# Vector-engine group loop split into a first trip and a loop over the rest, with the tensor-engine waits at group boundaries revised

A Trainium2 kernel in raw Bass, reviewed for correctness before it was run.

## The reference

~~~python
import numpy as np
import jax
import jax.numpy as jnp
def _softmax(x, axis=-1):
    return jax.nn.softmax(x, axis=axis)
def _gelu(x):
    return jax.nn.gelu(x, approximate=True)
def _silu(x):
    return jax.nn.silu(x)
def _sigmoid(x):
    return jax.nn.sigmoid(x)
def _layernorm(x, axis=-1, eps=1e-05):
    m = jnp.mean(x, axis=axis, keepdims=True)
    v = jnp.var(x, axis=axis, keepdims=True)
    return (x - m) / jnp.sqrt(v + eps)
def _scatter_add(tgt, idx, src, axis=0):
    return tgt.at[idx].add(src)
def _segment_sum(src, seg, n):
    return jax.ops.segment_sum(src, seg, n)
kernel_name = 'mk_flamingo_gated_d1_seqx_r2_b80310'
def setup_inputs(seed: int=0):
    np.random.seed(seed)
    _w = jnp.asarray
    def _rec_inputs():
        import jax
        import jax.numpy as jnp
        _rk = jax.random.key(seed)
        x = 7.22e-05 + 1 * jax.random.normal(jax.random.fold_in(_rk, 1), (4, 2048, 512), jnp.float32)
        _lenS = 2048 - jax.random.randint(jax.random.fold_in(_rk, 7), (4,), 0, max(1, 2048 // 4) + 1, jnp.int32)
        _lenS2 = 77 - jax.random.randint(jax.random.fold_in(_rk, 8), (4,), 0, max(1, 77 // 4) + 1, jnp.int32)
        _ctx_1024P = jax.random.normal(jax.random.fold_in(_rk, 11), (4, 16, 512), jnp.float32)
        _ctx_1024c = jax.random.dirichlet(jax.random.fold_in(_rk, 511), 0.3 * jnp.ones((16,), jnp.float32), (4, 77))
        _ctx_1024t = jnp.einsum('bsk,bkd->bsd', _ctx_1024c, _ctx_1024P)
        _ctx_1024t = _ctx_1024t * jax.lax.rsqrt(jnp.mean(jnp.square(_ctx_1024t)) + 1e-12) * 0.953939
        ctx_1024 = 4.13588e-05 + 0.999923 * (_ctx_1024t + 0.3 * jax.random.normal(jax.random.fold_in(_rk, 611), (4, 77, 512), jnp.float32))
        _validS = jnp.arange(2048)[None, :] < _lenS[:, None]
        _validS2 = jnp.arange(77)[None, :] < _lenS2[:, None]
        _causal = jnp.tril(jnp.ones((2048, 2048), dtype=bool))
        mask_Bx1x1xS2_ik0 = jnp.where(jnp.broadcast_to(_validS2[:, None, None, :], (4, 1, 1, 77)), 0, 1).astype(jnp.int32)
        _g = jax.random.normal(jax.random.fold_in(_rk, 9001), (2, 1), jnp.float32)
        _g = jnp.sign(_g) * jnp.maximum(jnp.abs(_g), 1.0) + (_g == 0) * 1.0
        g_xattn = _g[0]
        g_ffn = _g[1]
        return (x, ctx_1024, mask_Bx1x1xS2_ik0, g_xattn, g_ffn)
    x, ctx_1024, mask_Bx1x1xS2_ik0, g_xattn, g_ffn = _rec_inputs()
    def _L0_xattn_setup():
        import jax, jax.numpy as jnp
        import numpy as np
        D_MODEL = 512
        NHEADS = 16
        D_K = D_MODEL // NHEADS
        B, S = (4, 1024)
        NEG = -1000000000000.0
        key = jax.random.key(seed)
        ks = jax.random.split(key, 8)
        scale = 1.0 / np.sqrt(D_MODEL)
        return {'query': jax.random.normal(ks[0], (B, S, D_MODEL), jnp.float32), 'key': jax.random.normal(ks[1], (B, S, D_MODEL), jnp.float32), 'value': jax.random.normal(ks[2], (B, S, D_MODEL), jnp.float32), 'mask': jax.random.randint(ks[3], (B, 1, 1, S), 0, 2, jnp.int32), 'Wq': jax.random.normal(ks[4], (D_MODEL, D_MODEL), jnp.float32) * scale, 'Wk': jax.random.normal(ks[5], (D_MODEL, D_MODEL), jnp.float32) * scale, 'Wv': jax.random.normal(ks[6], (D_MODEL, D_MODEL), jnp.float32) * scale, 'Wo': jax.random.normal(ks[7], (D_MODEL, D_MODEL), jnp.float32) * scale}
    _L0_xattn_all = _L0_xattn_setup()
    _L0_xattn_in = {k: v for k, v in _L0_xattn_all.items() if k in ('Wq', 'Wk', 'Wv', 'Wo')}
    del _L0_xattn_all
    def _L0_ffn_setup():
        import jax, jax.numpy as jnp
        import numpy as np
        HIDDEN = 512
        INNER = 2048
        def _weight_quant(w):
            scale = 1.0 / jnp.clip(jnp.mean(jnp.abs(w)), 1e-05)
            wq = jnp.clip(jnp.round(w * scale), -1.0, 1.0) / scale
            return w + jax.lax.stop_gradient(wq - w)
        def _act_quant(x):
            scale = 127.0 / jnp.clip(jnp.max(jnp.abs(x), axis=-1, keepdims=True), 1e-05)
            xq = jnp.clip(jnp.round(x * scale), -128.0, 127.0) / scale
            return x + jax.lax.stop_gradient(xq - x)
        def _bitlinear(x, w):
            return jnp.einsum('bsi,oi->bso', _act_quant(x), _weight_quant(w))
        key = jax.random.key(seed)
        k0, k1, k2, k3 = jax.random.split(key, 4)
        x = jax.random.normal(k0, (4, 1024, HIDDEN), dtype=jnp.float32)
        w_gate = jax.random.normal(k1, (INNER, HIDDEN), dtype=jnp.float32) / np.sqrt(HIDDEN)
        w_up = jax.random.normal(k2, (INNER, HIDDEN), dtype=jnp.float32) / np.sqrt(HIDDEN)
        w_down = jax.random.normal(k3, (HIDDEN, INNER), dtype=jnp.float32) / np.sqrt(INNER)
        return {'x': x, 'w_gate': w_gate, 'w_up': w_up, 'w_down': w_down}
    _L0_ffn_all = _L0_ffn_setup()
    _L0_ffn_in = {k: v for k, v in _L0_ffn_all.items() if k in ('w_gate', 'w_up', 'w_down')}
    del _L0_ffn_all
    return {'x': x, 'ctx_1024': ctx_1024, 'mask_Bx1x1xS2_ik0': mask_Bx1x1xS2_ik0, 'g_xattn': g_xattn, 'g_ffn': g_ffn, 'L0_xattn_Wq': _L0_xattn_in['Wq'], 'L0_xattn_Wk': _L0_xattn_in['Wk'], 'L0_xattn_Wv': _L0_xattn_in['Wv'], 'L0_xattn_Wo': _L0_xattn_in['Wo'], 'L0_ffn_w_gate': _L0_ffn_in['w_gate'], 'L0_ffn_w_up': _L0_ffn_in['w_up'], 'L0_ffn_w_down': _L0_ffn_in['w_down']}
def reference(x, ctx_1024, mask_Bx1x1xS2_ik0, g_xattn, g_ffn, L0_xattn_Wq, L0_xattn_Wk, L0_xattn_Wv, L0_xattn_Wo, L0_ffn_w_gate, L0_ffn_w_up, L0_ffn_w_down):
    import jax
    import jax.numpy as jnp
    def _L0_xattn_ref(query, key, value, mask, Wq, Wk, Wv, Wo):
        import jax, jax.numpy as jnp
        import numpy as np
        D_MODEL = 512
        NHEADS = 16
        D_K = D_MODEL // NHEADS
        B, S = (4, 1024)
        NEG = -1000000000000.0
        b = query.shape[0]
        def split_heads(x, W):
            y = jnp.einsum('bsd,ed->bse', x, W)
            return y.reshape(b, -1, NHEADS, D_K).transpose(0, 2, 1, 3)
        q = split_heads(query, Wq)
        k = split_heads(key, Wk)
        v = split_heads(value, Wv)
        scores = jnp.einsum('bhqd,bhkd->bhqk', q, k) / jnp.sqrt(jnp.float32(D_K))
        scores = jnp.where(mask == 0, jnp.float32(NEG), scores)
        weights = jax.nn.softmax(scores, axis=-1)
        out = jnp.einsum('bhqk,bhkd->bhqd', weights, v)
        out = out.transpose(0, 2, 1, 3).reshape(b, -1, D_MODEL)
        out = jnp.einsum('bsd,ed->bse', out, Wo)
        return out
    def _L0_ffn_ref(x, w_gate, w_up, w_down):
        import jax, jax.numpy as jnp
        import numpy as np
        HIDDEN = 512
        INNER = 2048
        def _weight_quant(w):
            scale = 1.0 / jnp.clip(jnp.mean(jnp.abs(w)), 1e-05)
            wq = jnp.clip(jnp.round(w * scale), -1.0, 1.0) / scale
            return w + jax.lax.stop_gradient(wq - w)
        def _act_quant(x):
            scale = 127.0 / jnp.clip(jnp.max(jnp.abs(x), axis=-1, keepdims=True), 1e-05)
            xq = jnp.clip(jnp.round(x * scale), -128.0, 127.0) / scale
            return x + jax.lax.stop_gradient(xq - x)
        def _bitlinear(x, w):
            return jnp.einsum('bsi,oi->bso', _act_quant(x), _weight_quant(w))
        gate = jax.nn.silu(_bitlinear(x, w_gate))
        up = _bitlinear(x, w_up)
        return _bitlinear(gate * up, w_down)
    x = x + jnp.tanh(g_xattn[0]) * _L0_xattn_ref(_layernorm(x, axis=-1), ctx_1024, ctx_1024, mask_Bx1x1xS2_ik0, L0_xattn_Wq, L0_xattn_Wk, L0_xattn_Wv, L0_xattn_Wo)
    x = x + jnp.tanh(g_ffn[0]) * _L0_ffn_ref(_layernorm(x, axis=-1), L0_ffn_w_gate, L0_ffn_w_up, L0_ffn_w_down)
    return x
_drawn_inputs = setup_inputs
def setup_inputs(seed=0):
    import zlib
    import numpy as np
    out = dict(_drawn_inputs(seed))
    spreads = {}
    factors = {}
    for name, (base, spread) in spreads.items():
        noise = np.random.default_rng([zlib.crc32(name.encode()), seed]).standard_normal(out[name].shape)
        drawn = base * np.exp(spread * noise) if base else spread * noise
        out[name] = jnp.asarray(drawn.astype(out[name].dtype))
    for name, factor in factors.items():
        out[name] = (out[name] * factor).astype(out[name].dtype)
    return out
~~~

## The kernel before

This version passed the check below.

Parts that the change does not touch are left out, as marked.

~~~python
import concourse.bass as bass
from concourse import mybir
from contextlib import ExitStack
B, S, DM = 4, 2048, 512
NK = 77
NH, DH = 16, 32
FF = 2048
P = 128
GT = 512
TT = GT // P
NG = B * S // GT
GPB = S // GT
KC = DM // P
HC = P // DH
SROWS = HC * NK
PJ = 3
PR = -(-SROWS // PJ)
SPAD = PR * PJ
VC = P + HC
FN = FF // GT
FK = FF // P
MAGIC = 1.5 * 2.0 ** 23
EPS = 1e-5
QSHIFT = 2.0 ** -9
TOP = 2.0 ** 14
def gated_cross_attention_and_ternary_ffn(nc, x, ctx4, mask_keys, mask_cols, mask_rows, gates, wqT, wkT, wvT, woT,
                                          wgT, wuT, wdT, ident_c, sel_c, tmask_c, bmask_c, out):
    f32, f16, bf16 = mybir.dt.float32, mybir.dt.float16, mybir.dt.bfloat16
    f8, i32 = mybir.dt.float8e4, mybir.dt.int32
    ALU, ACT, AX = mybir.AluOpType, mybir.ActivationFunctionType, mybir.AxisListType
    from concourse import bass_isa
    RADD, RMAX = bass_isa.ReduceOp.add, bass_isa.ReduceOp.max
    x_v = x.rearrange("b s d -> (b s) d").rearrange("(g t p) d -> g p t d", t=TT, p=P)
    out_v = out.rearrange("b s d -> (b s) d").rearrange("(g t p) d -> g p t d", t=TT, p=P)
    ctx = ExitStack()
    with ctx:
        def sb(name, shape, dt):
            return ctx.enter_context(nc.sbuf_tensor(name, shape, dt))
        def sem(name):
            return ctx.enter_context(nc.semaphore(name))
        wq_hi, wq_lo = sb("wq_hi", [P, KC, DM], f16), sb("wq_lo", [P, KC, DM], f16)
        wo_hi, wo_lo = sb("wo_hi", [P, KC, DM], f16), sb("wo_lo", [P, KC, DM], f16)
        k_hi, k_lo = sb("k_hi", [P, B, KC, SPAD], f16), sb("k_lo", [P, B, KC, SPAD], f16)
        v_hi = sb("v_hi", [PR, B, KC, PJ, VC], f16)
        v_lo = sb("v_lo", [PR, B, KC, PJ, P], f16)
        tern = [sb(n, [P, 4 * FF], f8) for n in ("tern_gate", "tern_up", "tern_down")]
        ident = sb("ident", [P, P], f32)
        ident16 = sb("ident16", [P, P], bf16)
        sel = sb("sel", [P, KC, SPAD], bf16)
        tmask = sb("tmask", [P, TT], f32)
        con = sb("con", [P, 32], f32)
        xbig = sb("xbig", [P, 3 * TT * DM], f32)
        xs = xbig[:, 0:2 * TT * DM].rearrange("p (u t d) -> p u t d", u=2, t=TT)
        x2 = xbig[:, 2 * TT * DM:].rearrange("p (t d) -> p t d", t=TT)
        xn = sb("xn", [P, 2, DM], f32)
# ... lines 56 to 82 left out
        AMAX, AQ, SQ, CG, KAP, HMX, HCL, HAQ, HRC, HSC, HOUT = range(11)
        hmx = sb("hmx", [P, 2, FN], f32)
        lnc = sb("lnc", [P, 3, TT], f32)
        pb = [ctx.enter_context(nc.psum_tensor(f"bank{i}", [P, 512], f32)) for i in range(8)]
        consts_in, wq_in, wk_in, wv_in, ctx_in = (sem(n) for n in ("consts_in", "wq_in", "wk_in", "wv_in", "ctx_in"))
        tern_in, x_in, stored = sem("tern_in"), sem("x_in"), [sem(f"stored{t}") for t in range(TT)]
        vp_in = sem("vp_in")
        dve_step, act_step, pool_step = sem("dve_step"), sem("act_step"), sem("pool_step")
# ... lines 91 to 102 left out
        aT_mm, aT_hi_ready, aT_lo_ready, wo_mm, x2_ready = (
            sem(n) for n in ("aT_mm", "aT_hi_ready", "aT_lo_ready", "wo_mm", "x2_ready"))
        ln2_stats, ln2_rstd, ln2_amax, ln2_scale, ffn_scalars, z_ready, z_norm, xqT_mm, xqT_ready = (
            sem(n) for n in ("ln2_stats", "ln2_rstd", "ln2_amax", "ln2_scale", "ffn_scalars", "z_ready", "z_norm",
                             "xqT_mm", "xqT_ready"))
        gu_mm, tanh_ready, silu_ready, hmul_ready, hmax_ready, hscale_ready, hq_ready, hT_mm, hT_ready = (
            sem(n) for n in ("gu_mm", "tanh_ready", "silu_ready", "hmul_ready", "hmax_ready", "hscale_ready",
                             "hq_ready", "hT_mm", "hT_ready"))
        down_mm, out_ready = sem("down_mm"), sem("out_ready")
        (GX, GF, WQM, WOM, KM, VM, S_WQ, S_WO, S_K, S_V, I_WQ, I_WO, I_K, I_V, ESC, YSC, M_G, M_U, M_D, R_G, R_U, R_D,
         CG0, KAP0, OUT0, ACC) = range(26)
        def c(i, n=1, rows=P):
            return con[0:rows, i:i + n]
        wk32, wv32, wq32, wo32 = (region[:, i * FF:(i + 1) * FF].rearrange("p (k n) -> p k n", k=KC) for i in range(4))
# ... lines 117 to 142 left out
        RS = 6 + 6 * TT + TT
        DS = TT + 1 + 2 * KC + 4 * TT + TT * (FN + 5)
        block = ctx.enter_context(nc.Block())
        @block.sync
        def _(sp):
            for dst, src in ((ident[:, :], ident_c), (tmask[:, :], tmask_c), (bmask[:, :, :], bmask_c),
                             (mi_cols, mask_cols), (mi_keys, mask_keys), (mi_rows, mask_rows), (c(GX, 2), gates), (sel32, sel_c)):
# ... lines 150 to 160 left out
            for g in range(2):
                if g:
                    sp.wait_ge(x_in, 16 * g)
                sp.dma_start(xs[:, g, :, :], x_v[g]).then_inc(x_in, 16)
            for i, w in enumerate((wgT, wuT, wdT)):
                if i:
                    sp.wait_ge(tern_ready, i)
                sp.dma_start(region[:, :], w).then_inc(tern_in, 16)
            def store(g):
                for t in range(TT):
                    sp.wait_ge(out_ready, g * TT + (t + 1))
                    sp.dma_start(out_v[bass.ds(g, 1), :, t, :].rearrange("g p d -> (g p) d"), x2[:, t, :]).then_inc(stored[t], 16)
            with sp.Fori(0, NG - 2) as g:
                sp.wait_ge(x2_ready, g * TT + TT)
                sp.wait_ge(x_in, g * 16 + 32)
                sp.dma_start(xs[:, bass.ds(g % 2, 1), :, :].rearrange("p u t d -> p (u t) d"),
                             x_v[bass.ds(g + 2, 1)].rearrange("g p t d -> (g p) t d")).then_inc(x_in, 16)
                store(g)
            with sp.Fori(NG - 2, NG) as g:
                store(g)
            for t in range(TT):
                sp.wait_ge(stored[t], 16 * NG)
        @block.gpsimd
        def _(pool):
            n_step = [0]
            def link(ins):
                n_step[0] += 1
                ins.then_inc(pool_step, 1)
# ... lines 189 to 193 left out
            pool.wait_ge(kmax_ready, 1)
            nc.gpsimd.partition_all_reduce(c(KM), c(KM), P, RMAX).then_inc(kmax_all, 1)
            pool.wait_ge(vmax_ready, 1)
            nc.gpsimd.partition_all_reduce(c(VM), c(VM), P, RMAX).then_inc(vmax_all, 1)
            pool.wait_ge(wmax_ready, 2)
            nc.gpsimd.partition_all_reduce(c(WQM, 2), c(WQM, 2), P, RMAX).then_inc(wmax_all, 1)
            for i in range(3):
                pool.wait_ge(wsum_ready, i + 1)
                nc.gpsimd.partition_all_reduce(c(M_G + i), c(M_G + i), P, RADD).then_inc(wsum_all, 1)
            with pool.Fori(0, NG) as g:
                pool.wait_ge(ln1_stats, g + 1)
                ve, y, t1, t2 = (rs1[:, i, :] for i in range(4))
                s1 = [0]
                def step1(ins):
                    s1[0] += 1
                    ins.then_inc(rstd_step, 1)
                    pool.wait_ge(rstd_step, g * RS + s1[0])
                def newton(ve, y, t1, t2, var, last):
                    n = ve.shape[1]
                    eps, neg_half, three_halves = (lnc[:, i, 0:n] for i in range(3))
# ... lines 214 to 230 left out
        @block.scalar
        def _(act):
            n_step = [0]
            def link(ins):
                n_step[0] += 1
                ins.then_inc(act_step, 1)
# ... lines 237 to 241 left out
            for i in range(3):
                act.wait_ge(wclip_ready, i + 1)
                nc.scalar.activation(tern[i][:, :], region[:, :], ACT.Copy, bias=-MAGIC, saturate=False).then_inc(tern_ready, 1)
            def a_hi(act, g, cc):
                act.wait_ge(aT_mm, g * KC + (cc + 1))
                nc.scalar.activation(aT_hi[:, cc, :], pb[4][:, :], ACT.Copy).then_inc(aT_hi_ready, 1)
            with act.Fori(0, NG) as g:
# ... lines 249 to 255 left out
                for cc in range(KC):
                    for j in range(PJ):
# ... lines 258 to 262 left out
                        nc.scalar.activation(p32[0:PR, j, :], pb[5 + j][0:PR, :], ACT.Exp, scale=c(ESC, rows=PR)).then_inc(exp_ready, 1)
                        if j == 0 and cc >= 2:
                            act.wait_ge(pv_mm, g * (KC * 2) + 2 * (cc - 1))
                        nc.scalar.activation(p_hi[0:PR, cc % 2, j, :], pb[5 + j][0:PR, :], ACT.Exp, scale=c(ESC, rows=PR)).then_inc(p_hi_ready, 1)
                a_hi(act, g, KC - 1)
                for t in range(TT):
                    act.wait_ge(xqT_mm, g * TT + (t + 1))
                    nc.scalar.activation(xqT[:, :, t * P:(t + 1) * P], pb[4 + t][:, :].rearrange("p (c n) -> p c n", c=KC),
                                         ACT.Copy, bias=-MAGIC).then_inc(xqT_ready, 1)
                for t in range(TT + 1):
                    if t < TT:
                        act.wait_ge(ffn_scalars, g * (2 * TT) + (2 * t + 2))
                    for n in range(FN):
                        if t < TT:
                            act.wait_ge(gu_mm, g * (TT * FN) + (t * FN + n + 1))
                            if n == 0 and t >= 2:
                                act.wait_ge(hT_mm, g * (TT * FN) + (t - 1) * FN)
                            nc.scalar.activation(h[:, t % 2, n * GT:(n + 1) * GT], pb[2 * (n % 2)][:, :], ACT.Tanh,
                                                 scale=fs[:, t, CG:CG + 1]).then_inc(tanh_ready, 1)
                        if t and n == 1:
                            u = t - 1
                            act.wait_ge(hscale_ready, g * TT + (u + 1))
                            nc.scalar.activation(h[:, u % 2, :], h[:, u % 2, :], ACT.Copy, bias=MAGIC,
                                                 scale=fs[:, u, HSC:HSC + 1]).then_inc(hq_ready, 1)
                    if t:
                        for n in range(FN):
                            act.wait_ge(hT_mm, g * (TT * FN) + (u * FN + n + 1))
                            if n == 0 and u >= 2:
                                act.wait_ge(down_mm, g * TT + (u - 1))
                            nc.scalar.activation(hT[:, u % 2, 4 * n:4 * n + 4, :], pb[n][:, :].rearrange("p (c n) -> p c n", c=KC),
                                                 ACT.Copy, bias=-MAGIC).then_inc(hT_ready, 1)
        @block.vector
        def _(dve):
            n_step = [0]
            V = nc.vector
            def link(ins):
                n_step[0] += 1
                ins.then_inc(dve_step, 1)
                dve.wait_ge(dve_step, n_step[0])
            def power_scale(mx, s, inv):
                link(V.tensor_scalar(mx, mx, 1e-20, None, ALU.max))
                link(V.tensor_scalar(mx.bitcast(i32), mx.bitcast(i32), 0x7F800000, None, ALU.bitwise_and))
                link(V.reciprocal(s, mx))
# ... lines 306 to 309 left out
            link(V.tensor_scalar(keep_cols, mi_cols, 0, None, ALU.not_equal))
            link(V.tensor_scalar(drop_cols, keep_cols, -1.0, 1.0, ALU.mult, ALU.add))
            link(V.tensor_reduce(kn, keep_cols.rearrange("p (b n) -> p b n", b=B), AX.X, ALU.add))
            link(V.tensor_scalar(none_kept, kn, 0.0, None, ALU.is_equal))
            link(V.tensor_scalar(kn, kn, 1.0, None, ALU.max))
            link(V.reciprocal(kn, kn))
            link(V.tensor_scalar(w_keys, mi_keys, 0, None, ALU.not_equal))
            link(V.tensor_tensor(w_keys, w_keys, none_kept[0:NK, :], ALU.add))
            link(V.tensor_scalar(w_rows, mi_rows, 0, None, ALU.not_equal))
            link(V.tensor_tensor(w_rows.rearrange("p (j b) -> p j b", j=PJ), w_rows.rearrange("p (j b) -> p j b", j=PJ),
                                 none_kept[0:PR, :].unsqueeze(1).to_broadcast([PR, PJ, B]), ALU.add))
            keep4 = keep_cols.rearrange("p (b n) -> p b n", b=B)
            drop4 = drop_cols.rearrange("p (b n) -> p b n", b=B)
            for cc in range(KC):
                dve.wait_ge(k_mm, cc + 1)
                src = pb[cc][:, 0:B * NK].rearrange("p (b n) -> p b n", b=B)
                link(V.tensor_tensor(kt32[:, cc], src, keep4, ALU.mult))
                link(V.tensor_reduce(ksum[:, 0:B], kt32[:, cc], AX.X, ALU.add))
                link(V.tensor_tensor(ksum[:, 0:B], ksum[:, 0:B], kn, ALU.mult))
                for b in range(B):
                    link(V.scalar_tensor_tensor(kt32[:, cc, b], drop4[:, b], ksum[:, b:b + 1], kt32[:, cc, b], ALU.mult, ALU.add))
            kflat = xT[:, 0:KC * B * NK]
            V.tensor_reduce(c(KM), kflat, AX.X, ALU.max, apply_absolute_value=True).then_inc(kmax_ready, 1)
            dve.wait_ge(kmax_all, 1)
            power_scale(c(KM), c(S_K), c(I_K))
# ... lines 335 to 343 left out
            for b in range(B):
                dve.wait_ge(v_mm, b + 1)
                link(V.tensor_scalar(v32[:, b, :], pb[4 + b][0:NK, :], w_keys[:, b:b + 1], None, ALU.mult))
            V.tensor_reduce(c(VM, rows=NK), aT[0:NK, :], AX.X, ALU.max, apply_absolute_value=True).then_inc(vmax_ready, 1)
            dve.wait_ge(vmax_all, 1)
            power_scale(c(VM), c(S_V), c(I_V))
# ... lines 350 to 355 left out
            dve.wait_ge(wq_in, 32)
            V.tensor_reduce(c(WQM), wq32, AX.XY, ALU.max, apply_absolute_value=True).then_inc(wmax_ready, 1)
            V.tensor_reduce(c(WOM), wo32, AX.XY, ALU.max, apply_absolute_value=True).then_inc(wmax_ready, 1)
            dve.wait_ge(wmax_all, 1)
            power_scale(c(WQM), c(S_WQ), c(I_WQ))
# ... lines 361 to 374 left out
                    link(V.tensor_tensor(v_hi[:, b, cc, :, 0:P], vhi_p[:, :, b, cols], bmask[:, :, 0:P], ALU.mult))
                    link(V.tensor_tensor(v_lo[:, b, cc, :, :], vlo_p[:, :, b, cols], bmask[:, :, 0:P], ALU.mult))
                    for j in range(PJ):
                        link(V.tensor_scalar(v_hi[:, b, cc, j, P:VC], bmask[:, j, P:VC], w_rows[:, j * B + b:j * B + b + 1], None, ALU.mult))
            V.tensor_copy(sel[:, :, :], sel32).then_inc(attn_ready, 1)
            dve.wait_ge(attn_ready, 1)
            for i in range(3):
                dve.wait_ge(tern_in, 16 * (i + 1))
                link(V.tensor_reduce(rs1[:, :, :].rearrange("p a b -> p (a b)"), region[:, :].rearrange("p (a n) -> p a n", a=16), AX.X, ALU.add,
                                     apply_absolute_value=True))
                V.tensor_reduce(c(M_G + i), rs1[:, :, :], AX.XY, ALU.add).then_inc(wsum_ready, 1)
                dve.wait_ge(wsum_all, i + 1)
                link(V.tensor_scalar(c(M_G + i), c(M_G + i), 1.0 / (DM * FF), EPS, ALU.mult, ALU.max))
                link(V.reciprocal(c(R_G + i), c(M_G + i)))
                link(V.tensor_scalar(region[:, :], region[:, :], c(R_G + i), 1.0, ALU.mult, ALU.min))
                V.tensor_scalar(region[:, :], region[:, :], -1.0, MAGIC, ALU.max, ALU.add).then_inc(wclip_ready, 1)
            link(V.tensor_scalar(c(CG0), c(M_G), 0.5, None, ALU.mult))
            link(V.tensor_tensor(c(KAP0), c(CG0), c(M_U), ALU.mult))
            link(V.tensor_tensor(c(OUT0), c(M_D), c(GF), ALU.mult))
            dve.wait_ge(tern_ready, 3)
            base = n_step[0]
            with dve.Fori(0, NG) as g:
                s = [0]
                def step(ins):
                    s[0] += 1
                    ins.then_inc(dve_loop, 1)
                    dve.wait_ge(dve_loop, g * DS + s[0])
                par = g % 2
                dve.wait_ge(x_in, g * 16 + 16)
                for t in range(TT):
                    xt = xs[:, bass.ds(par, 1), t, :].rearrange("p u d -> p (u d)")
                    step(V.bn_stats(st1[:, t, :], xt))
                V.memset(pace[:, :], 0.0)
                for t in range(TT):
                    ins = V.bn_aggr(mv1[:, t, :], st1[:, t, :])
                ins.then_inc(ln1_stats, 1)
                dve.wait_ge(ln1_rstd, g + 1)
                for t in range(TT):
                    if t >= 2:
                        dve.wait_ge(xT_mm, g * TT + (t - 1))
                    xt = xs[:, bass.ds(par, 1), t, :].rearrange("p u d -> p (u d)")
                    V.tensor_scalar(xn[:, t % 2, :], xt, mv1[:, t, 0:1], rs1[:, 1, t:t + 1],
                                    ALU.subtract, ALU.mult).then_inc(xn_ready, 1)
                for t in range(TT):
                    dve.wait_ge(xT_hi_ready, g * TT + (t + 1))
                    V.tensor_tensor(xT_lo[:, :, t * P:(t + 1) * P], pb[4 + t][:, :].rearrange("p (c n) -> p c n", c=KC),
                                    xT_hi[:, :, t * P:(t + 1) * P], ALU.subtract).then_inc(xT_lo_ready, 1)
                for cc in range(KC):
                    dve.wait_ge(q_hi_ready, g * KC + (cc + 1))
                    V.scalar_tensor_tensor(q_lo[:, cc, :], pb[4 + cc][:, :], QSHIFT, q_hi[:, cc, :],
                                           ALU.mult, ALU.subtract).then_inc(q_lo_ready, 1)
                for t in range(TT):
                    for cc in range(KC):
                        dve.wait_ge(s_mm, g * (TT * KC) + (t * KC + cc + 1))
                        V.tensor_reduce(nmax[:, t, HC * cc:HC * (cc + 1)],
                                        pb[4 + cc][:, 0:SROWS].rearrange("p (h n) -> p h n", h=HC), AX.X, ALU.max,
                                        negate=True).then_inc(smax_ready, 1)
                dve.wait_ge(smax_ready, g * (TT * KC) + TT * KC)
                step(V.tensor_copy(mhl[:, :, 0, :], nmax[:, :, :]))
                V.tensor_tensor(mhl[:, :, 1, :], nmax[:, :, :], mhl[:, :, 0, :], ALU.subtract).then_inc(mhl_ready, 1)
                dve.wait_ge(mT_mm, g + 1)
                V.tensor_tensor(mT[:, :, :], pb[4][:, 0:64].bitcast(bf16).unsqueeze(1).to_broadcast([P, TT, P]),
                                tmask[:, :].unsqueeze(2).to_broadcast([P, TT, P]), ALU.mult).then_inc(mT_ready, 1)
                def norm(cc, hf):
                    dve.wait_ge(pv_mm, g * (KC * 2) + (cc * 2 + hf + 1))
                    src = pb[4][:, 0:2 * VC].rearrange("p (t n) -> p t n", t=2)
                    step(V.reciprocal(rcp[:, hf, :, :], src[:, :, P:VC]))
                    V.tensor_tensor(at32[:, cc % 2, 2 * hf:2 * hf + 2, :].rearrange("p t (h d) -> p t h d", h=HC),
                                    src[:, :, 0:P].rearrange("p t (h d) -> p t h d", h=HC),
                                    rcp[:, hf, :, :].unsqueeze(3).to_broadcast([P, 2, HC, DH]), ALU.mult).then_inc(norm_ready, 1)
                def p_low(cc, j):
                    dve.wait_ge(exp_ready, g * (KC * PJ) + (cc * PJ + j + 1))
                    dve.wait_ge(p_hi_ready, g * (KC * PJ) + (cc * PJ + j + 1))
                    V.tensor_tensor(p_lo[0:PR, cc % 2, j, :], p32[0:PR, j, :], p_hi[0:PR, cc % 2, j, :],
                                    ALU.subtract).then_inc(p_lo_ready, 1)
                for cc in range(KC + 1):
                    if cc:
                        norm(cc - 1, 0)
                    if cc < KC:
                        p_low(cc, 0)
                    if cc:
                        norm(cc - 1, 1)
                    if cc < KC:
                        p_low(cc, 1)
                    if cc:
                        dve.wait_ge(aT_hi_ready, g * KC + cc)
                        V.tensor_tensor(aT_lo[:, cc - 1, :], pb[4][:, :], aT_hi[:, cc - 1, :], ALU.subtract).then_inc(aT_lo_ready, 1)
                    if cc < KC:
                        p_low(cc, 2)
                for t in range(TT):
                    xt = xs[:, bass.ds(par, 1), t, :].rearrange("p u d -> p (u d)")
                    f = lambda i: fs[:, t, i:i + 1]
                    zt = z[:, t % 2, :]
                    dve.wait_ge(wo_mm, g * TT + (t + 1))
                    dve.wait_ge(stored[t], g * 16)
                    V.scalar_tensor_tensor(x2[:, t, :], pb[4 + t][:, :], c(YSC), xt, ALU.mult, ALU.add).then_inc(x2_ready, 1)
                    dve.wait_ge(x2_ready, g * TT + (t + 1))
                    step(V.bn_stats(st2[:, t, :], x2[:, t, :]))
                    V.memset(pace[:, :], 0.0)
                    V.bn_aggr(mv2[:, t, :], st2[:, t, :]).then_inc(ln2_stats, 1)
                    dve.wait_ge(ln2_rstd, g * TT + (t + 1))
                    if t >= 2:
                        dve.wait_ge(xqT_mm, g * TT + (t - 1))
                    step(V.tensor_scalar(zt, x2[:, t, :], mv2[:, t, 0:1], rs2[:, t, 1:2], ALU.subtract, ALU.mult))
                    step(V.tensor_reduce(f(AMAX), zt, AX.X, ALU.max, apply_absolute_value=True))
                    V.tensor_scalar(f(AQ), f(AMAX), EPS, 1.0 / 127.0, ALU.max, ALU.mult).then_inc(ln2_scale, 1)
                    dve.wait_ge(ln2_scale, g * TT + (t + 1))
                    step(V.reciprocal(f(SQ), f(AQ)))
                    V.tensor_scalar(zt, zt, f(SQ), MAGIC, ALU.mult, ALU.add).then_inc(z_ready, 1)
                for t in range(TT + 1):
                    if t < TT:
                        for n in range(FN):
                            ht = h[:, t % 2, n * GT:(n + 1) * GT]
                            k = t * FN + n + 1
                            dve.wait_ge(tanh_ready, g * (TT * FN) + k)
                            V.scalar_tensor_tensor(ht, ht, 1.0, pb[2 * (n % 2)][:, :], ALU.add, ALU.mult).then_inc(silu_ready, 1)
                            dve.wait_ge(silu_ready, g * (TT * FN) + k)
                            V.tensor_tensor(ht, ht, pb[2 * (n % 2) + 1][:, :], ALU.mult).then_inc(hmul_ready, 1)
                            dve.wait_ge(hmul_ready, g * (TT * FN) + k)
                            step(V.tensor_reduce(hmx[:, t % 2, n:n + 1], ht, AX.X, ALU.max, apply_absolute_value=True))
                        f = lambda i: fs[:, t, i:i + 1]
                        dve.wait_ge(ffn_scalars, g * (2 * TT) + (2 * t + 2))
                        step(V.tensor_reduce(f(HMX), hmx[:, t % 2, :], AX.X, ALU.max))
                        step(V.tensor_scalar(f(HCL), f(HMX), f(KAP), EPS, ALU.mult, ALU.max))
                        step(V.tensor_scalar(f(HAQ), f(HCL), 1.0 / 127.0, None, ALU.mult))
                        step(V.reciprocal(f(HRC), f(HAQ)))
                        V.tensor_tensor(f(HSC), f(HRC), f(KAP), ALU.mult).then_inc(hscale_ready, 1)
                        step(V.tensor_tensor(f(HOUT), f(HAQ), c(OUT0), ALU.mult))
                    if t:
                        u = t - 1
                        dve.wait_ge(down_mm, g * TT + (u + 1))
                        V.scalar_tensor_tensor(x2[:, u, :], pb[2][:, :], fs[:, u, HOUT:HOUT + 1], x2[:, u, :],
                                               ALU.mult, ALU.add).then_inc(out_ready, 1)
                assert s[0] == DS, s[0]
        @block.tensor
        def _(pe):
            T = nc.tensor
            def mm3(dst, a_hi_, a_lo_, b_hi_, b_lo_, first, last):
                T.matmul(dst, a_hi_, b_hi_, start=first, stop=False)
                T.matmul(dst, a_hi_, b_lo_, start=False, stop=False)
                return T.matmul(dst, a_lo_, b_hi_, start=False, stop=last)
            pe.wait_ge(wk_in, 16)
            pe.wait_ge(ctx_in, 16)
            for cc in range(KC):
                for k in range(KC):
                    ins = T.matmul(pb[cc][:, 0:B * NK].rearrange("p (b n) -> p b n", b=B), wk32[:, k, cc * P:(cc + 1) * P],
                                   ctx32[:, k, :, 0:NK], start=(k == 0), stop=(k == KC - 1))
                ins.then_inc(k_mm, 1)
            pe.wait_ge(wv_in, 16)
            for b in range(B):
                for k in range(KC):
                    ins = T.matmul(pb[4 + b][0:NK, :], ctx32[:, k, b, 0:NK], wv32[:, k, :], start=(k == 0), stop=(k == KC - 1))
                ins.then_inc(v_mm, 1)
            pe.wait_ge(attn_ready, 1)
            pe.wait_ge(tern_ready, 3)
            with pe.Fori(0, NG) as g:
                kb = bass.ds(g // GPB, 1)
                def keys(which, cc, lo, n):
                    return which[:, kb, cc, lo:lo + n].rearrange("p b n -> p (b n)")
                def vals(which, cc, j):
                    return which[:, kb, cc, j, :].rearrange("p b n -> p (b n)")
                for t in range(TT):
                    pe.wait_ge(xn_ready, g * TT + (t + 1))
                    pe.wait_ge(xqT_ready, g * TT)
                    for cc in range(KC):
                        ins = T.transpose(pb[4 + t][:, cc * P:(cc + 1) * P], xn[:, t % 2, cc * P:(cc + 1) * P], ident[:, :])
                    ins.then_inc(xT_mm, 1)
                pe.wait_ge(xT_lo_ready, g * TT + TT)
                for cc in range(KC):
                    for k in range(KC):
                        cols = slice(cc * P, (cc + 1) * P)
                        ins = mm3(pb[4 + cc][:, :], wq_hi[:, k, cols], wq_lo[:, k, cols], xT_hi[:, k, :], xT_lo[:, k, :], k == 0, k == KC - 1)
                    ins.then_inc(q_mm, 1)
                pe.wait_ge(q_lo_ready, g * KC + KC)
                for t in range(TT):
                    for cc in range(KC):
                        if t:
                            pe.wait_ge(smax_ready, g * (TT * KC) + (t - 1) * KC + cc + 1)
                        T.matmul(pb[4 + cc][:, 0:SROWS], q_hi[:, cc, t * P:(t + 1) * P], keys(k_hi, cc, 0, SROWS),
                                 start=True, stop=True).then_inc(s_mm, 1)
                pe.wait_ge(mhl_ready, g + 1)
                T.transpose(pb[4][:, 0:64].bitcast(bf16), mhl[:, :, :, :].rearrange("p t u h -> p (t u h)"), ident16[:, :]).then_inc(mT_mm, 1)
                def scores(cc, j):
                    if cc:
                        pe.wait_ge(p_hi_ready, g * (KC * PJ) + (cc * PJ + j + 1 - PJ))
                    elif j == 0:
                        pe.wait_ge(mT_ready, g + 1)
                    dst = pb[5 + j][0:PR, :]
                    mm3(dst, keys(k_hi, cc, j * PR, PR), keys(k_lo, cc, j * PR, PR), q_hi[:, cc, :], q_lo[:, cc, :], True, False)
                    T.matmul(dst, sel[:, cc, j * PR:(j + 1) * PR], mT[:, :, :].rearrange("p t n -> p (t n)"),
                             start=False, stop=True).then_inc(st_mm, 1)
                def weighted(cc, hf):
                    if hf == 0:
                        pe.wait_ge(p_lo_ready, g * (KC * PJ) + (cc * PJ + PJ))
                        if cc:
                            pe.wait_ge(aT_lo_ready, g * KC + cc)
                    else:
                        pe.wait_ge(norm_ready, g * (KC * 2) + (cc * 2 + 1))
                    for t in (2 * hf, 2 * hf + 1):
                        o = (t % 2) * VC
                        tok = slice(t * P, (t + 1) * P)
                        for j in range(PJ):
                            hi = p_hi[0:PR, cc % 2, j, tok]
                            T.matmul(pb[4][:, o:o + VC], hi, vals(v_hi, cc, j), start=(j == 0), stop=False)
                            T.matmul(pb[4][:, o:o + P], hi, vals(v_lo, cc, j), start=False, stop=False)
                            ins = T.matmul(pb[4][:, o:o + VC], p_lo[0:PR, cc % 2, j, tok], vals(v_hi, cc, j), start=False, stop=(j == PJ - 1))
                    ins.then_inc(pv_mm, 1)
                def attn_transpose(cc):
                    pe.wait_ge(norm_ready, g * (KC * 2) + (cc * 2 + 2))
                    for t in range(TT):
                        ins = T.transpose(pb[4][:, t * P:(t + 1) * P], at32[:, cc % 2, t, :], ident[:, :])
                    ins.then_inc(aT_mm, 1)
                for cc in range(KC + 1):
# ... lines 588 to 597 left out
                    if cc < KC:
                        scores(cc, 2)
                pe.wait_ge(aT_lo_ready, g * KC + KC)
                pe.wait_ge(p_hi_ready, g * (KC * PJ) + KC * PJ)
                for t in range(TT):
                    tok = slice(t * P, (t + 1) * P)
                    for cc in range(KC):
                        ins = mm3(pb[4 + t][:, :], aT_hi[:, cc, tok], aT_lo[:, cc, tok], wo_hi[:, cc, :], wo_lo[:, cc, :], cc == 0, cc == KC - 1)
                    ins.then_inc(wo_mm, 1)
                for t in range(TT):
                    pe.wait_ge(z_ready, g * TT + (t + 1))
                    for cc in range(KC):
                        ins = T.transpose(pb[4 + t][:, cc * P:(cc + 1) * P], z[:, t % 2, cc * P:(cc + 1) * P], ident[:, :])
                    ins.then_inc(xqT_mm, 1)
                for t in range(TT + 1):
                    if t < TT:
                        pe.wait_ge(xqT_ready, g * TT + (t + 1))
                        tok = slice(t * P, (t + 1) * P)
                        for n in range(FN):
                            if n >= 2:
                                pe.wait_ge(hmul_ready, g * (TT * FN) + (t * FN + n - 1))
                            elif t == 1:
                                pe.wait_ge(hmul_ready, g * (TT * FN) + (n + 3))
                            elif n == 1:
                                pe.wait_ge(out_ready, g * TT + max(t - 1, 0))
                            T.ldweights(xqT[:, 0, tok], tile_position=(0, 0))
                            for w in range(2):
                                for k in range(KC):
                                    ins = T.matmul(pb[2 * (n % 2) + w][:, :], xqT[:, k, tok],
                                                   tern[w][:, k * FF + n * GT:k * FF + (n + 1) * GT], start=(k == 0), stop=(k == KC - 1))
                            ins.then_inc(gu_mm, 1)
                    if t:
                        u = t - 1
                        pe.wait_ge(hq_ready, g * TT + (u + 1))
                        for n in range(FN):
                            if t < TT:
                                pe.wait_ge(hmul_ready, g * (TT * FN) + (t * FN + 3 + n // 2))
                            elif n == 2:
                                pe.wait_ge(out_ready, g * TT + u)
                            for k in range(4):
                                ins = T.transpose(pb[n][:, k * P:(k + 1) * P], h[:, u % 2, (4 * n + k) * P:(4 * n + k + 1) * P], ident[:, :])
                            ins.then_inc(hT_mm, 1)
                        for k in range(FK):
                            if k in (0, 12):
                                pe.wait_ge(hT_ready, g * (TT * FN) + (u * FN + (4 if k else 3)))
                                T.ldweights(hT[:, u % 2, k, :], tile_position=(0, 0))
                            ins = T.matmul(pb[2][:, :], hT[:, u % 2, k, :], tern[2][:, k * GT:(k + 1) * GT], start=(k == 0), stop=(k == FK - 1))
                        ins.then_inc(down_mm, 1)
def _constants():
    import numpy as np
    sel = np.zeros((P, KC, SPAD), np.float32)
    bmask = np.zeros((PR, PJ, VC), np.float32)
# ... lines 650 to 657 left out
def kernel(x, ctx_1024, mask_Bx1x1xS2_ik0, g_xattn, g_ffn, L0_xattn_Wq, L0_xattn_Wk, L0_xattn_Wv, L0_xattn_Wo,
           L0_ffn_w_gate, L0_ffn_w_up, L0_ffn_w_down):
    import numpy as np
    import concourse.bacc as bacc
    from concourse.bass_utils import run_bass_kernel_spmd
    def chunked(w):
        w = np.asarray(w).T
        return w.reshape(-1, P, w.shape[1]).transpose(1, 0, 2).reshape(P, -1)
    mask = np.asarray(mask_Bx1x1xS2_ik0)[:, 0, 0, :]
    heads = np.tile(mask, (1, HC))
# ... lines 668 to 681 left out
    }
    nc = bacc.Bacc("TRN2", target_bir_lowering=False, num_devices=1)
    arrays, args = {}, []
    for name, a in laid.items():
        a = np.ascontiguousarray(a)
        arrays[f"in_{name}"] = a
        args.append(nc.dram_tensor(f"in_{name}", a.shape, mybir.dt.from_np(a.dtype), kind="ExternalInput").ap())
    args.append(nc.dram_tensor("out_y", (B, S, DM), mybir.dt.float32, kind="ExternalOutput").ap())
# ... lines 690 to 693 left out
~~~

## The change

The change trims waits that hold by construction. The Vector engine's group body becomes a function that is emitted once for group 0, where no earlier store can be pending, and once inside a loop over groups 1 to 15. On the Tensor engine, the wait before the layernorm transposes and the first-tile wait on the previous group's output are dropped, because other waits already order those accesses. The reduce-op import and the slice for the input buffer's parity are tidied along the way.

~~~diff
--- before.py
+++ after.py
@@ -27,10 +27,9 @@
                                           wgT, wuT, wdT, ident_c, sel_c, tmask_c, bmask_c, out):
     f32, f16, bf16 = mybir.dt.float32, mybir.dt.float16, mybir.dt.bfloat16
     f8, i32 = mybir.dt.float8e4, mybir.dt.int32
     ALU, ACT, AX = mybir.AluOpType, mybir.ActivationFunctionType, mybir.AxisListType
-    from concourse import bass_isa
-    RADD, RMAX = bass_isa.ReduceOp.add, bass_isa.ReduceOp.max
+    RADD, RMAX = bass.bass_isa.ReduceOp.add, bass.bass_isa.ReduceOp.max
     x_v = x.rearrange("b s d -> (b s) d").rearrange("(g t p) d -> g p t d", t=TT, p=P)
     out_v = out.rearrange("b s d -> (b s) d").rearrange("(g t p) d -> g p t d", t=TT, p=P)
     ctx = ExitStack()
     with ctx:
@@ -392,18 +391,18 @@
             link(V.tensor_tensor(c(KAP0), c(CG0), c(M_U), ALU.mult))
             link(V.tensor_tensor(c(OUT0), c(M_D), c(GF), ALU.mult))
             dve.wait_ge(tern_ready, 3)
             base = n_step[0]
-            with dve.Fori(0, NG) as g:
+            def group(g, first):
                 s = [0]
                 def step(ins):
                     s[0] += 1
                     ins.then_inc(dve_loop, 1)
                     dve.wait_ge(dve_loop, g * DS + s[0])
-                par = g % 2
+                par = bass.ds(g % 2, 1)
                 dve.wait_ge(x_in, g * 16 + 16)
                 for t in range(TT):
-                    xt = xs[:, bass.ds(par, 1), t, :].rearrange("p u d -> p (u d)")
+                    xt = xs[:, par, t, :].rearrange("p u d -> p (u d)")
                     step(V.bn_stats(st1[:, t, :], xt))
                 V.memset(pace[:, :], 0.0)
                 for t in range(TT):
                     ins = V.bn_aggr(mv1[:, t, :], st1[:, t, :])
@@ -411,9 +410,9 @@
                 dve.wait_ge(ln1_rstd, g + 1)
                 for t in range(TT):
                     if t >= 2:
                         dve.wait_ge(xT_mm, g * TT + (t - 1))
-                    xt = xs[:, bass.ds(par, 1), t, :].rearrange("p u d -> p (u d)")
+                    xt = xs[:, par, t, :].rearrange("p u d -> p (u d)")
                     V.tensor_scalar(xn[:, t % 2, :], xt, mv1[:, t, 0:1], rs1[:, 1, t:t + 1],
                                     ALU.subtract, ALU.mult).then_inc(xn_ready, 1)
                 for t in range(TT):
                     dve.wait_ge(xT_hi_ready, g * TT + (t + 1))
@@ -461,13 +460,14 @@
                         V.tensor_tensor(aT_lo[:, cc - 1, :], pb[4][:, :], aT_hi[:, cc - 1, :], ALU.subtract).then_inc(aT_lo_ready, 1)
                     if cc < KC:
                         p_low(cc, 2)
                 for t in range(TT):
-                    xt = xs[:, bass.ds(par, 1), t, :].rearrange("p u d -> p (u d)")
+                    xt = xs[:, par, t, :].rearrange("p u d -> p (u d)")
                     f = lambda i: fs[:, t, i:i + 1]
                     zt = z[:, t % 2, :]
                     dve.wait_ge(wo_mm, g * TT + (t + 1))
-                    dve.wait_ge(stored[t], g * 16)
+                    if not first:
+                        dve.wait_ge(stored[t], g * 16)
                     V.scalar_tensor_tensor(x2[:, t, :], pb[4 + t][:, :], c(YSC), xt, ALU.mult, ALU.add).then_inc(x2_ready, 1)
                     dve.wait_ge(x2_ready, g * TT + (t + 1))
                     step(V.bn_stats(st2[:, t, :], x2[:, t, :]))
                     V.memset(pace[:, :], 0.0)
@@ -504,9 +504,12 @@
                         u = t - 1
                         dve.wait_ge(down_mm, g * TT + (u + 1))
                         V.scalar_tensor_tensor(x2[:, u, :], pb[2][:, :], fs[:, u, HOUT:HOUT + 1], x2[:, u, :],
                                                ALU.mult, ALU.add).then_inc(out_ready, 1)
-                assert s[0] == DS, s[0]
+                assert s[0] == DS
+            group(0, True)
+            with dve.Fori(1, NG) as g:
+                group(g, False)
         @block.tensor
         def _(pe):
             T = nc.tensor
             def mm3(dst, a_hi_, a_lo_, b_hi_, b_lo_, first, last):
@@ -534,9 +537,8 @@
                 def vals(which, cc, j):
                     return which[:, kb, cc, j, :].rearrange("p b n -> p (b n)")
                 for t in range(TT):
                     pe.wait_ge(xn_ready, g * TT + (t + 1))
-                    pe.wait_ge(xqT_ready, g * TT)
                     for cc in range(KC):
                         ins = T.transpose(pb[4 + t][:, cc * P:(cc + 1) * P], xn[:, t % 2, cc * P:(cc + 1) * P], ident[:, :])
                     ins.then_inc(xT_mm, 1)
                 pe.wait_ge(xT_lo_ready, g * TT + TT)
@@ -617,10 +619,10 @@
                             if n >= 2:
                                 pe.wait_ge(hmul_ready, g * (TT * FN) + (t * FN + n - 1))
                             elif t == 1:
                                 pe.wait_ge(hmul_ready, g * (TT * FN) + (n + 3))
-                            elif n == 1:
-                                pe.wait_ge(out_ready, g * TT + max(t - 1, 0))
+                            elif n == 1 and t >= 2:
+                                pe.wait_ge(out_ready, g * TT + t - 1)
                             T.ldweights(xqT[:, 0, tok], tile_position=(0, 0))
                             for w in range(2):
                                 for k in range(KC):
                                     ins = T.matmul(pb[2 * (n % 2) + w][:, :], xqT[:, k, tok],
~~~

## The check

The check is the build for the chip, then a run in the instruction-level simulator with its race detector on. The run must end, and the outputs must be finite and agree with the reference within bounds. The ways it can end:

A. it passes
B. a data race: two accesses to the same memory (SBUF, PSUM or DRAM) that nothing orders, a PSUM bank conflict among them
C. a semaphore race: a wait that different increments can meet, or an increment or clear that is not ordered with a wait and can change what the wait sees
D. deadlock or hang: instructions wait on each other for ever, whether the build finds the cycle, the simulator stops, or the run times out
E. NaN or inf turns up in an output or on the way
F. wrong values: finite, but they differ from the reference by more than the check allows
G. a read of memory that was never written or still holds another tile's data, or an access out of bounds
H. the build refuses the kernel: no space, an operand or instruction that the hardware rules do not allow, or a check of the builder such as low-precision accumulation
I. the chip stops the program with an error

## The review, before the run

Two waits on the Tensor engine are gone, so their banks come first.

**Banks 4 to 7 at a group's start.** `pe.wait_ge(xqT_ready, g * TT)` kept `T.transpose(pb[4 + t]...)` of group g behind ScalarE's read of `pb[4 + t]` into `xqT` in group g-1. In group g-1 the same engine runs `pe.wait_ge(xqT_ready, g * TT + (t + 1))` for t = 0..3. The last of these demands (g-1)·4 + 4 = 4g, exactly the removed value. The feed-forward part touches only banks 0 to 3, so nothing reads banks 4 to 7 after that. At g = 0 the removed wait was for 0, and `attn_ready` covers the setup reads of `pb[4 + b]`.

**Bank 2 at t = 0, n = 1.** This place deserves the least trust. The old wait was `out_ready >= g*TT`. It kept the gate matmul into `pb[2]` behind VectorE's last `scalar_tensor_tensor(x2[:, u, :], pb[2]...)` of group g-1. Inside group g-1 the Tensor engine itself reaches only 4(g-1)+3, through `elif n == 2`, so the fourth output needs another path.
- First path: VectorE issues that read before group g's `xn_ready` increments, and the Tensor engine waits for all four of those. This relies on one engine finishing in order, as `ln1_stats` on the last `bn_aggr` already does.
- Second path, by semaphores alone: `out_ready` reaches 4g, SP then issues the store for t = 3, and `stored[3]` reaches 16g. VectorE waits `stored[t], g * 16` before writing `x2[:, 3]`. It later increments `z_ready` to 4g+4, which the Tensor engine waits for before any gate matmul.

For g >= 1 the `stored` wait is still emitted. For g = 0 there is no earlier output.

**The other banks there.** Banks 0, 1 and 3 were last read by ScalarE into `hT`, and the engine waited for `hT_ready` up to u·4+4. For t = 2 and 3 the new condition gives g·4+1 and g·4+2, as before. Tile t = 1 still takes the `hmul_ready` branch.

**First trip.** With g = 0 the skipped `stored` wait was for zero. The remaining waits are positive: `xT_mm` and `xqT_mm` are guarded by t >= 2, `aT_hi_ready` by cc >= 1, and `x_in` asks for 16.

**Self-semaphore counts.** Each call makes 4 + 1 + 8 + 16 + 4·(4+5) = 65 steps, equal to DS. `s` restarts in each call. Group 0 ends at 65, and the loop's first step waits for 1·65+1 = 66. Over 16 groups the total is 1040, as before. All other producers and consumers still count 16 groups, because 0 plus `Fori(1, NG)` covers each index once. SP's `Fori(NG - 2, NG)` already uses a nonzero start.

**Hazards where the peeled trip meets the code around it.** The setup's last scalar writes go through `link`, which waits. `tern_ready >= 3` still precedes group 0. The loop never gave a cross-engine barrier, so peeling removes none.

**Indices.** `bass.ds(g % 2, 1)` becomes `ds(0, 1)` on the first trip and still yields a unit dimension for `"p u d -> p (u d)"`. Reusing one slice object follows `kb` in the tensor block. SP's reload of `xs` still waits `x2_ready` at g·4+4.

**Build.** `bass.bass_isa` must be an attribute of the imported module. The code shown does not prove this, so a small risk stays. The Vector program grows by one unrolled body. No shape, dtype or engine rule is touched.

**Numerics, hang, unwritten memory.** Arithmetic and order per engine are unchanged, so values and initialised reads stay as they were. Removing waits cannot create a cycle. Each revised semaphore keeps a single producing engine.

Chances: A 93%, B 3%, C 1%, D 0.5%, E 0.3%, F 0.5%, G 0.4%, H 1%, I 0.3%.

Forecast: A

## The result

The version passed the check.

## Which parts matter

Each of these was run through the same check:

- the change without its part at lines 31 to 32 (from `from concourse import bass_isa`) of the kernel before: passed the check
- the change without its part at lines 538 to 622 (from `pe.wait_ge(xqT_ready, g * TT)`) of the kernel before: passed the check

## Why

The check passed, and the printed code gives elsewhere every order that the two removed Tensor-engine waits gave.

**Banks 4 to 7 at a group's start.** The removed `pe.wait_ge(xqT_ready, g * TT)` kept the layernorm transposes into `pb[4 + t]` behind ScalarE's copy of those banks into `xqT`. For g >= 1 the same engine has already passed `pe.wait_ge(xqT_ready, g * TT + (t + 1))` in the group before. Its last value, at t = 3, is 4(g-1) + 4 = 4g, the very value removed. The printed feed-forward code after that wait uses banks 0 to 3 only. For g = 0 the old wait asked for 0, and `pe.wait_ge(attn_ready, 1)` stands after the linked setup reads of `pb[4 + b]`.

**Bank 2 at t = 0, n = 1.** The old wait asked for `out_ready` to reach 4g. Without it, a semaphore chain remains:
- VectorE's last read of `pb[2]` in group g-1 raises `out_ready` to 4g.
- SP waits for that value before it issues the store of tile 3, which brings `stored[3]` to 16g.
- VectorE runs `dve.wait_ge(stored[t], g * 16)` before it writes `x2[:, 3, :]`, and later raises `z_ready` to 4g + 4.
- The Tensor engine waits for that `z_ready` before the `xqT` transpose of tile 3, which comes before any gate matmul of the group.

A shorter path runs through VectorE's own order to `xn_ready`. The runs do not show which path the race detector used.

Banks 0, 1 and 3 hang on `hT_ready`. The wait at k = 12 asks for all four copies of a tile, and it precedes the next group in the same engine's order.

**The peeled trip.** `if not first:` drops the wait only for group 0, where it asked for 0. In the loop it stays, and it is a link of the chain above. Dropping it in every trip would let VectorE write `x2` while a store still reads it, and would leave bank 2 to the shorter path (not run).

**Counts.** One call makes 4 + 1 + 8 + 16 + 36 = 65 steps, which is `DS`. Group 0 ends at 65 and the loop's first step waits for 66. `Fori(1, NG)` with `group(0, True)` covers 16 groups. Starting the loop at 0 would give VectorE 17 bodies against 16 elsewhere (not run).

**The kept condition.** `elif n == 1 and t >= 2` still asks for 4g + 1 at t = 2 and 4g + 2 at t = 3, as before. At t = 2 the matmul into `pb[2]` would otherwise have no printed wait on VectorE's output read of tile 0. A slip to `t >= 3` would open that race (not run).

**What the runs decide.** The change without its Tensor-engine part passed too, so the two waits can be present together or absent together under this check. The change without its import part passed, so both spellings of the reduce-op import build. No run left out the peeled trip alone. No run shows whether any of this saves time.

## On a chip

The simulator pass does not show that a chip run gives the same result, and no chip run is shown. By the Trainium skill's page "PSUM — Partial Sum Buffer", two engines in one bank and quadrant at the same time raise an error and mostly spoil data. The code's semaphore chain excludes that for bank 2 at the group boundary without relying on timing, since it waits for the full 16g on `stored[3]`, a semaphore with one store in flight at a time.

## The review in hindsight

The forecast was right. The step that best supports it was the second path for bank 2: "VectorE waits `stored[t], g * 16` before writing `x2[:, 3]`", carried on to `z_ready` at 4g + 4. It replaced a removed wait by values the code still enforces, and it did not lean on one engine finishing in order.

The equality of (g-1)·4 + 4 with the removed `xqT_ready` value settled the other removal in the same way. The step count of 65 and its restart in each call closed the counting risk from the peeled trip.

The review left `bass.bass_isa` open as a small build risk, which was fair on the printed code. The passing build closed it. No real flaw stands out.

## What to carry to other kernels

When a wait is deleted, work out the number it asked for and look for that number, or a chain of semaphores that implies it, earlier in the same engine's code. If the chain passes through other engines, check that the same change did not drop one of its links; here the `stored` wait had to stay for every group but the first. When one trip is peeled off a loop, recount the step semaphore across the seam and check that the loop's start index moved with it.
